# A change to a kernel

A Trainium2 kernel in raw Bass. Each change is traced through the code before it is run; then its result is given, and at the end why.

## The inputs

The reference program's inputs, by name, type and shape:

~~~text
x: float32 [64, 256, 256]
ctx_1024: float32 [64, 120, 256]
g_xattn: float32 [2]
g_ffn: float32 [2]
L0_xattn_Wq: float32 [1024, 256]
L0_xattn_Wk: float32 [1024, 256]
L0_xattn_Wv: float32 [1024, 256]
L0_xattn_Wo: float32 [256, 1024]
L0_xattn_bo: float32 [256]
L0_ffn_gate_w: float32 [256, 8]
L0_ffn_gate_b: float32 [8]
L0_ffn_expert_w: float32 [8, 256, 256]
L0_ffn_expert_b: float32 [8, 256]
L1_xattn_wq: float32 [256, 256]
L1_xattn_bq: float32 [256]
L1_xattn_wk: float32 [256, 256]
L1_xattn_bk: float32 [256]
L1_xattn_wv: float32 [256, 256]
L1_xattn_bv: float32 [256]
L1_xattn_wo: float32 [256, 256]
L1_xattn_bo: float32 [256]
L1_ffn_router_indices: int32 [512, 2]
L1_ffn_routing_weights: float32 [512, 8]
L1_ffn_gate_up_proj: float32 [8, 256, 512]
L1_ffn_gate_up_proj_bias: float32 [8, 512]
L1_ffn_down_proj: float32 [8, 256, 256]
L1_ffn_down_proj_bias: float32 [8, 256]
~~~

## The kernel

This version passes the check below. Parts that the changes do not touch are left out, as marked.

~~~python
from contextlib import ExitStack
import concourse.bass as bass
from concourse import mybir
F32 = mybir.dt.float32
F32R = mybir.dt.float32r
I32 = mybir.dt.int32
ALU = mybir.AluOpType
ACT = mybir.ActivationFunctionType
AX_X = mybir.AxisListType.X
P = 128
B, S, D = 64, 256, 256
NK = 120
T = S // P
KD = D // P
H = 16
DH0, DH1 = 64, 16
# ... lines 17 to 23 stand in the diff
EPS = 1e-5
THRESHOLD = 0.1
SWIGLU_ALPHA, LIMIT = 1.702, 7.0
# ... lines 27 to 55 stand in the diff
def fills(bank, j):
    return [job for job in JOBS if BANK[job] == bank and 0 <= j + AHEAD[job[0][0]] < B]
BEFORE = [{j: sum(len(fills(bank, u)) for u in range(-1, j)) for j in range(-1, B + 2)} for bank in range(NG)]
X_K, X_V, X_Q, X_MAX, X_MAXT = ([(name, c) for c in range(n)] for name, n in (
# ... lines 60 to 65 stand in the diff
    return [(name, k, batch[name[0]]) for name, k in ORDER if batch[name[0]] is not None]
class Signal:
    def __init__(self, sem, per):
        self.sem, self.per = sem, per
    def wait(self, eng, i, k):
        value = i * self.per + k
        if isinstance(value, int) and value <= 0:
            return
        eng.wait_ge(self.sem, value)
class Ring:
    def __init__(self, banks, filled, emptied):
        self.banks, self.filled, self.emptied = banks, filled, emptied
    def bank(self, job):
        return self.banks[BANK[job]]
    def count(self, i, job):
        bank, ahead = BANK[job], AHEAD[job[0][0]]
# ... lines 82 to 88 left out
    def to_fill(self, eng, i, job, *used):
        jobs = job if isinstance(job, list) else [job]
        for job in jobs:
            self.reached(eng, self.emptied, job, self.count(i, job) - 1)
        self.all_empty(eng, i, [u for u in used if BANK[u] not in [BANK[job] for job in jobs]])
    def full(self, eng, i, job):
        self.reached(eng, self.filled, job, self.count(i, job))
    def empty(self, eng, i, job):
        self.reached(eng, self.emptied, job, self.count(i, job))
    def all_empty(self, eng, i, jobs):
        for bank in range(NG):
            last = [job for job in jobs if BANK[job] == bank]
            if last:
                self.empty(eng, i, max(last, key=lambda job: (-AHEAD[job[0][0]], JOBS.index(job))))
    def has_filled(self, ins, job):
        ins.then_inc(self.filled[BANK[job]], 1)
    def has_emptied(self, ins, job):
        ins.then_inc(self.emptied[BANK[job]], 1)
def flamingo_stack(nc, x, ctx, gates, wq, wk, wv, wo, bo, gate_b, ew, eb, w1, w1k, w1v, bqkv1, bo1,
                   router_idx, router_w, gu, gu_b, dn, dn_b, out):
    es = ExitStack()
    with es:
        def sb(name, shape, dt=F32):
            return es.enter_context(nc.sbuf_tensor(name, shape, dt))
        def pb(name):
            return es.enter_context(nc.psum_tensor(name, [P, 512], F32))
        def sem(name):
            return es.enter_context(nc.semaphore(name))
        def signal(name, per=1):
            return Signal(sem(name), per)
# ... lines 119 to 125 left out
        w1k_s, w1v_s = sb("w1k_s", [P, KD, D]), sb("w1v_s", [P, KD, D])
        eb3 = sb("eb3", [P, D], F32R)
        stage = (wk_s, wv_s)
        def w1q_s(n):
            return w1_s[n][:, 0:KD * D].rearrange("p (k n) -> p k n", k=KD)
        def w1o_s(n):
# ... lines 132 to 139 stand in the diff
        bqkv1_s = sb("bqkv1_s", [P, 3, KD])
        neg_half, eps = sb("neg_half", [P, TT]), sb("eps", [P, T])
        x_in = sb("x_in", [P, T, D])
        x_res = sb("x_res", [P, T, D])
        x_st6, x_mv, x_rstd = sb("x_st6", [P, T, 6]), sb("x_mv", [P, T, 2]), sb("x_rstd", [P, 2, T])
        xT = pair("xT", [P, KD, S])
        q = pair("q", [P, NPAIR, S])
        kT = pair("kT", [P, NPAIR, NK])
        kmx, half = sb("kmx", [P, NPAIR, 2, NK], F32R), sb("half", [P, 2])
        vx = sb("vx", [P, H, P])
        x_nm, x_nmT = sb("x_nm", [P, T, P]), sb("x_nmT", [P, S], F32R)
        xn = sb("xn", [P, T, D])
        ctx_in, ctxT = sb("ctx_in", [NK, D]), sb("ctxT", [P, KD, NK])
        prob = sb("prob", [NK, 2, 2, 2, S])
        an, inv = sb("an", [P, 3, S]), sb("inv", [64, 2, 2 * S])
        x1 = sb("x1", [P, T, D])
# ... lines 156 to 159 left out
        wT = sb("wT", [P, S], F32R)
        q1 = pair("q1", [P, KD, S])
        k1 = pair("k1", [P, KD, NK])
        kbd1 = pair("kbd1", [P, KD, HR1, NK])
        VX1 = H * P + 4 * DH1 + P
        vx1 = sb("vx1", [P, VX1])
# ... lines 166 to 179 stand in the diff
        split_hi, split_lo = sem("split_hi"), sem("split_lo")
        gate_zeroed = sem("gate_zeroed")
        tanh_done, const_done, setup_done = sem("tanh_done"), sem("const_done"), sem("setup_done")
        ring = Ring(g_banks, [sem(f"filled{n}") for n in range(NG)], [sem(f"emptied{n}") for n in range(NG)])
        x_loaded, ctx_loaded, ctx1_loaded = (signal("x_loaded", 16), signal("ctx_loaded", 16),
                                             signal("ctx1_loaded", 16))
        x_stats, x_rs, x_resd, x_normed = (signal("x_stats", 2), signal("x_rs", 2), signal("x_resd"),
                                           signal("x_normed"))
        x_hi = signal("x_hi", 7)
        x_kmx = signal("x_kmx", 2)
        x_scored, x_probs, x_mixed = (signal("x_scored", QUADS), signal("x_probs", QUADS),
                                      signal("x_mixed", NPAIR))
        x_logged, y_logged = signal("x_logged", NPAIR), signal("y_logged", 2)
        x_recip, x_attn = signal("x_recip", NPAIR), signal("x_attn", NPAIR)
        x_out_in, x_made = signal("x_out_in"), signal("x_made")
        y_out_in, y_made = signal("y_out_in"), signal("y_made")
        x_attn_hi, x_attn_lo = signal("x_attn_hi", NPAIR), signal("x_attn_lo", NPAIR)
        y_stats, y_rs, y_resd, y_normed = (signal("y_stats", 4), signal("y_rs", 4), signal("y_resd"),
                                           signal("y_normed", 2))
# ... lines 199 to 207 stand in the diff
        (m_norm, m_rs, m_coef, m_tr, m_trc, m_up, m_gate, m_upc, m_sig, m_inter, m_down, m_acc, m_stored, m_glu) = (
            sem(n) for n in ("m_norm", "m_rs", "m_coef", "m_tr", "m_trc", "m_up", "m_gate", "m_upc", "m_sig",
                             "m_inter", "m_down", "m_acc", "m_stored", "m_glu"))
        x_rows = x.rearrange("b (t p) d -> b p t d", p=P)
        out_rows = out.rearrange("b (t p) d -> b p t d", p=P)
        def flat(a):
            return a.rearrange("p k n -> p (k n)")
# ... lines 215 to 217 left out
        xmT = vx1[:, 0:KD * NTOK].rearrange("p (k n) -> p k n", k=KD)
# ... lines 219 to 226 left out
        rw_s, idx_s, idx_f = sb("rw_s", [P, TT, NE]), sb("idx_s", [P, TT, 2], I32), sb("idx_f", [P, TT, 2])
        gu_b_s, expert_no = sb("gu_b_s", [P, NE, KD, 2]), sb("expert_no", [P, NE])
# ... lines 229 to 244 left out
        splits = [(flat(wq), flat(wq_s[0][:]), flat(wq_s[1][:])), (flat(wo), flat(wo_s[0][:]), flat(wo_s[1][:]))]
        splits += [(ew[:, k, :], ew_s[0][:, k, :], ew_s[1][:, k, :]) for k in range(KD)]
        splits += [(w1, w1_s[0][:], w1_s[1][:])]
        NSPLIT = len(splits)
# ... lines 249 to 256 stand in the diff
        def _(sp):
# ... lines 258 to 279 stand in the diff
            sp.dma_start(w1k_s[:], w1k).then_inc(last_in, 16)
            sp.dma_start(w1v_s[:], w1v).then_inc(last_in, 16)
            sp.wait_ge(split_lo, NSPLIT)
            sp.dma_start(wk_s[:], wk).then_inc(last_in, 16)
            sp.dma_start(wv_s[:], wv).then_inc(last_in, 16)
            def y_out(i, _):
                y_made.wait(sp, i, 1)
                sp.dma_start(out_rows[i], y_x3[:]).then_inc(y_stored.sem, 16)
            run(sp, {"z_out": y_out})
            sp.wait_ge(y_stored.sem, 16 * B)
            for b in range(NTOK // S):
                sp.dma_start(xm[:, b * T:(b + 1) * T, :], out_rows[b]).then_inc(m_in, 16)
            sp.wait_ge(m_zeroed, 1)
            sp.dma_start(eb_s[0:NE, :], dn_b).then_inc(m_in, 16)
            for e in range(NE):
                if e >= 2:
                    sp.wait_ge(m_up, KD * (e - 1))
                sp.dma_start(gu_s[e % 2], gu[e]).then_inc(m_gu_in[e % 2], 16)
                if e >= 2:
                    sp.wait_ge(m_down, e)
                sp.dma_start(dn_s[e % 2][:], dn[e]).then_inc(m_dn_in[e % 2], 16)
            sp.wait_ge(m_acc, 1 + NE)
            for b in range(NTOK // S):
                sp.dma_start(out_rows[b], xm[:, b * T:(b + 1) * T, :]).then_inc(m_stored, 16)
            sp.wait_ge(m_stored, 16 * (NTOK // S))
        @block.gpsimd
        def _(pool):
            g = nc.gpsimd
            for tile, value in ((ident, 0.0), (own_head, 1.0), (x_nm, 0.0), (y_nm, 0.0), (neg_half, -0.5), (eps, EPS), (y_x3, 0.0), (vx1, 0.0)):
                g.memset(tile[:], value).then_inc(const_done, 1)
            g.iota(expert_no[:], pattern=[[1, NE]], base=0, channel_multiplier=0,
                   allow_small_or_imprecise_dtypes=True).then_inc(const_done, 1)
            g.memset(vx[:], 1.0).then_inc(const_done, 1)
            pool.wait_ge(const_done, ZEROED)
# ... lines 314 to 323 stand in the diff
                stats.wait(pool, i, k_stats)
                g.tensor_tensor(rs[:, 0, :], mv[:, :, 1], eps[:], ALU.add).then_inc(done.sem, 1)
                done.wait(pool, i, k + 1)
                g.tensor_tensor(rs[:, 1, :], rs[:, 0, :], neg_half[:, 0:T], ALU.pow).then_inc(done.sem, 1)
            def n_norm(i, _):
                rstd(x_mv, x_rstd, x_stats, 2, x_rs, 0, i)
            def n_res(i, _):
                x_loaded.wait(pool, i, 16)
                x_made.wait(pool, i, 0)
# ... lines 333 to 336 left out
            def y_stat3(i, _):
                rstd(y_mv, y_rstd, y_stats, 4, y_rs, 2, i)
            def y_res(i, _):
                y_stored.wait(pool, i, 0)
                g.tensor_tensor(y_x3[:], x1[:], bo1_tg[:].unsqueeze(1).broadcast_to([P, T, D]),
                                ALU.add).then_inc(y_resd.sem, 1)
# ... lines 343 to 353 stand in the diff
                g.tensor_tensor(kmx[:, 4 * c:4 * c + 4, :, :],
                                kT[0][:, 4 * c:4 * c + 4, :].bitcast(F32).unsqueeze(2).broadcast_to([P, 4, 2, NK]),
                                half[:].unsqueeze(1).unsqueeze(3).broadcast_to([P, 4, 2, NK]),
                                ALU.mult).then_inc(x_kmx.sem, 1)
# ... lines 358 to 368 left out
            pool.wait_ge(m_rs, 1)
            g.tensor_tensor(m_rstd[:, 1, :], m_rstd[:, 0, :], neg_half[:], ALU.pow).then_inc(m_rs, 1)
            g.memset(m_cT, 0.0).then_inc(m_rs, 1)
        @block.scalar
# ... lines 373 to 387 stand in the diff
                a.copy(gate_s[n][:, :, 0:NE],
                       w1_s[n][:, 2 * KD * D:].rearrange("p (k n) -> p k n", k=KD))
            a.copy(ident_r[0:64, :], ident[0:64, 0:NPAIR])
            a.copy(ident_r[64:128, :], ident[64:128, 64:64 + NPAIR]).then_inc(setup_done, 1)
            def hi_of(done, i, job, cols, dst):
                ring.full(act, i, job)
                a.copy(dst, ring.bank(job)[:, 0:cols]).then_inc(done.sem, 1)
# ... lines 395 to 406 left out
            def p_load(i, _):
# ... lines 408 to 418 left out
            def biased_hi(i, job, cols, dst, b):
                ring.full(act, i, job)
                for m in range(KD):
                    last = a.activation(dst[:, m, :], ring.bank(job)[:, m * cols:(m + 1) * cols], ACT.Identity,
                                        bias=bqkv1_s[:, b, m:m + 1])
                last.then_inc(y_hi.sem, 1)
            def y_k(i, _):
                y_kmask.wait(act, i, 0)
                biased_hi(i, Y_K, NK, k1[0], 1)
            def y_q(i, _):
                biased_hi(i, Y_Q, S, q1[0], 0)
            def y_v(i, _):
                ring.full(act, i, Y_V)
                v_rows = ring.bank(Y_V)[0:NK, 0:D].rearrange("p (j s d) -> p j s d", s=2, d=DH1)
                for slot in range(2):
                    last = a.copy(vx1_rows[0:NK, :, slot, DH1 * slot:DH1 * (slot + 1)], v_rows[:, :, slot, :])
                ring.has_emptied(last, Y_V)
            def y_gate(i, _):
# ... lines 437 to 439 left out
            def y_lg(i, _):
                ring.empty(act, i, Y_LG)
                a.activation(lg, lg, ACT.Exp).then_inc(y_exp.sem, 1)
            def y_wt(i, _):
                ring.full(act, i, Y_WT)
                for r in (EB_ROWS[0], EB_ROWS[2]):
                    last = a.copy(wT[r:r + NE, :], ring.bank(Y_WT)[0:NE, 0:S])
                last.then_inc(y_wt_hi.sem, 1)
            def x_maxt_copy(i, t):
                ring.full(act, i, X_MAXT[t])
                ring.has_emptied(a.copy(x_nmT[:, t * P:(t + 1) * P], ring.bank(X_MAXT[t])[:, 0:P]), X_MAXT[t])
# ... lines 451 to 464 stand in the diff
                a.activation(dst, dst, ACT.Exp, scale=-1.0).then_inc(inverted.sem, 1)
            def x_pv(i, p):
                x_mixed.wait(act, i, p + 1)
# ... lines 468 to 483 stand in the diff
                x_made.wait(act, i, 1)
# ... lines 485 to 495 stand in the diff
            for n in range(KD * NE):
                act.wait_ge(m_gate, n + 1)
                if n >= 1:
                    act.wait_ge(m_inter, n)
                a.activation(m_s, m_g, ACT.Sigmoid, scale=SWIGLU_ALPHA).then_inc(m_sig, 1)
        @block.tensor
        def _(pe):
            t_ = nc.tensor
            pe.wait_ge(setup_done, SET_UP)
            pe.wait_ge(const_done, CONST)
            pe.wait_ge(split_lo, NSPLIT)
# ... lines 507 to 519 left out
            def both(parts, *at):
                return parts[0][at], parts[1][at]
            ALL = slice(None)
            def transposes(job, src, normed, k_normed):
                def step(i, _):
                    normed.wait(pe, i, k_normed)
                    ring.to_fill(pe, i, job)
                    for k in range(KD):
                        for t in range(T):
                            ins = t_.transpose(ring.bank(job)[:, k * S + t * P:k * S + (t + 1) * P],
                                               src[:, t, k * P:(k + 1) * P], ident[:])
                    ring.has_filled(ins, job)
                return step
            def ctx_transposes(job, src, loaded):
                def step(i, _):
                    loaded.wait(pe, i, 16)
                    ring.to_fill(pe, i, job)
                    for k in range(KD):
                        ins = t_.transpose(ring.bank(job)[:, k * NK:(k + 1) * NK], src[:, k * P:(k + 1) * P],
                                           ident[0:NK, 0:NK])
                    ring.has_filled(ins, job)
# ... lines 541 to 560 left out
            def x_max(i, n):
                t, c = n // 2, n % 2
                x_kmx.wait(pe, i, c + 1)
                ring.to_fill(pe, i, X_MAX[2 * n:2 * n + 2], *X_Q[2 * c:2 * c + 2])
                for job, pairs in zip(X_MAX[2 * n:2 * n + 2], ((0, 1), (2, 3))):
                    for u in pairs:
# ... lines 567 to 586 stand in the diff
                for u in range(2):
                    cols, p = slice(u * S, (u + 1) * S), 2 * g + u
                    for a, b in ((0, 0), (1, 0), (0, 1)):
                        for o in range(2):
                            rows = slice(64 * o, 64 * o + 64)
                            t_.matmul(scores[0:NK, o, cols], keys(rows, p)[a], queries(rows, p)[b],
                                      start=a + b == 0, stop=False)
                    for o in range(2):
                        rows = slice(64 * o, 64 * o + 64)
                        ins = t_.matmul(scores[0:NK, o, cols], ident_r[rows, p:p + 1].broadcast_to([64, NK]),
                                        nmT[rows, :], start=False, stop=True)
                return ins
            def x_st(i, g):
                ring.all_empty(pe, i, X_MAXT)
                if g >= 1:
# ... lines 602 to 613 stand in the diff
                    ring.all_empty(pe, i, X_V)
                if p >= 2:
                    x_attn.wait(pe, i, p - 1)
                elif p == 1:
                    y_made.wait(pe, i - 1, 0)
                for o in range(2):
                    ins = t_.matmul(pv[p % 2][:, o * S:(o + 1) * S], vx[0:NK, 2 * p + o, :], prob[:, p // 2 % 2, o, p % 2, :],
                                    start=True, stop=True)
# ... lines 622 to 641 stand in the diff
                if c == 0:
                    x_attn.wait(pe, i, NPAIR)
                x_attn_lo.wait(pe, i, k0 + 4)
                ins = products(pv[0][:, t * D:(t + 1) * D],
                               [(both(q, ALL, k, slice(t * P, (t + 1) * P)), both(wo_s, ALL, k, ALL))
                                for k in range(k0, k0 + 4)], first=k0 == 0, last=k0 == 4)
                if c == 3:
                    ins.then_inc(x_out_in.sem, 1)
            def y_k(i, _):
# ... lines 651 to 655 left out
            def y_v(i, _):
# ... lines 657 to 659 left out
            def y_gate(i, _):
# ... lines 661 to 669 left out
            def y_wt(i, _):
# ... lines 671 to 681 left out
            def y_ffn(i, j):
# ... lines 683 to 688 left out
            def y_q(i, _):
# ... lines 690 to 722 left out
            pe.wait_ge(m_trc, KD + 1)
            pe.wait_ge(m_in, 16 * (NTOK // S + 1))
# ... lines 725 to 751 left out
        def _(dve):
# ... lines 753 to 761 left out
            for n in range(NSPLIT):
                dve.wait_ge(split_hi, n + 1)
                v.tensor_tensor(splits[n][2], staged(n), splits[n][1].bitcast(F32), ALU.subtract).then_inc(split_lo, 1)
            dve.wait_ge(tanh_done, 1)
            v.tensor_scalar(bo_tg[:], bo_tg[:], tg[:, 0:1], None, ALU.mult).then_inc(setup_done, 1)
            v.tensor_scalar(bo1_tg[:], bo1_tg[:], tg[:, 1:2], None, ALU.mult).then_inc(setup_done, 1)
            v.memset(x_nmT[:].bitcast(F32), 0.0).then_inc(setup_done, 1)
            v.memset(y_nmT[:].bitcast(F32), 0.0).then_inc(setup_done, 1)
# ... lines 770 to 786 left out
            def n_stat(i, _):
                x_loaded.wait(dve, i, 16)
                statistics(x_in, x_st6, x_mv, x_stats)
            def n_norm(i, _):
                x_rs.wait(dve, i, 2)
                normalise(x_in, x_mv, x_rstd, xn, x_normed)
            def p_stat(i, _):
                x_made.wait(dve, i, 1)
                statistics(x1, y_st6, y_mv, y_stats)
            def p_norm(i, _):
                y_rs.wait(dve, i, 2)
                normalise(x1, y_mv, y_rstd, xn, y_normed)
            def y_stat3(i, _):
                ring.all_empty(dve, i, Y_FFN[6:8])
                statistics(x1, y_st6, y_mv, y_stats)
            def y_norm3(i, _):
                y_rs.wait(dve, i, 4)
                normalise(x1, y_mv, y_rstd, xn, y_normed)
            def lo_of(done, k, i, job, cols, dst, hi):
                done.wait(dve, i, k)
                ring.has_emptied(v.tensor_tensor(dst, ring.bank(job)[:, 0:cols], hi.bitcast(F32), ALU.subtract), job)
            def x_tr(i, _):
# ... lines 809 to 827 stand in the diff
            def y_tr(job, k):
                return lambda i, _: lo_of(y_hi, k, i, job, KD * S, flat(yT[1][:]), flat(yT[0][:]))
            def biased_lo(i, k, job, cols, parts, b):
                y_hi.wait(dve, i, k)
                for m in range(KD):
                    ins = v.scalar_tensor_tensor(out=parts[1][:, m, :], in0=ring.bank(job)[:, m * cols:(m + 1) * cols],
                                                 scalar=bqkv1_s[:, b, m:m + 1], in1=parts[0][:, m, :].bitcast(F32),
                                                 op0=ALU.add, op1=ALU.subtract)
                ring.has_emptied(ins, job)
            def y_k(i, _):
                y_kmask.wait(dve, i, 0)
# ... lines 839 to 858 stand in the diff
                done = y_gated
                ring.full(dve, i, Y_LG)
                logits = ring.bank(Y_LG)[:, 0:T * P].rearrange("p (t e) -> p t e", t=T)[:, :, 0:NE]
                v.tensor_reduce(lg_n[:, 0, :], logits, AX_X, ALU.max, negate=True).then_inc(done.sem, 1)
                done.wait(dve, i, 1)
                ring.has_emptied(v.tensor_tensor(lg, logits, over_experts(lg_n[:, 0, :]), ALU.add), Y_LG)
                ring.empty(dve, i, Y_LG)
                y_exp.wait(dve, i, 1)
                v.tensor_reduce(lg_n[:, 1, :], lg, AX_X, ALU.add).then_inc(done.sem, 1)
                done.wait(dve, i, 2)
                v.reciprocal(lg_n[:, 2, :], lg_n[:, 1, :]).then_inc(done.sem, 1)
                done.wait(dve, i, 3)
                v.tensor_tensor(lg, lg, over_experts(lg_n[:, 2, :]), ALU.mult).then_inc(done.sem, 1)
                done.wait(dve, i, 4)
                v.scalar_tensor_tensor(out=lg, in0=lg, scalar=THRESHOLD, in1=lg,
                                       op0=ALU.is_ge, op1=ALU.mult).then_inc(done.sem, 1)
                done.wait(dve, i, 5)
                v.tensor_reduce(lg_n[:, 1, :], lg, AX_X, ALU.add).then_inc(done.sem, 1)
                done.wait(dve, i, 6)
                v.scalar_tensor_tensor(out=lg_n[:, 3, :], in0=lg_n[:, 1, :], scalar=0.0, in1=lg_n[:, 1, :],
                                       op0=ALU.is_equal, op1=ALU.add).then_inc(done.sem, 1)
                done.wait(dve, i, 7)
                v.reciprocal(lg_n[:, 2, :], lg_n[:, 3, :]).then_inc(done.sem, 1)
                done.wait(dve, i, 8)
                v.scalar_tensor_tensor(out=lg, in0=lg, scalar=tg[:, 2:3], in1=over_experts(lg_n[:, 2, :]),
                                       op0=ALU.mult, op1=ALU.mult).then_inc(done.sem, 1)
            def y_wt(i, _):
# ... lines 886 to 892 left out
            def y_ffn(i, j):
# ... lines 894 to 905 left out
            def y_attn_split(i, m):
                y_attn_hi.wait(dve, i, m + 1)
                v.scalar_tensor_tensor(out=q1[1][:, m, :], in0=an[:, m, :], scalar=bqkv1_s[:, 2, m:m + 1],
                                       in1=q1[0][:, m, :].bitcast(F32), op0=ALU.add,
                                       op1=ALU.subtract).then_inc(y_attn_lo.sem, 1)
            def x_out(i, c):
                if c == 3:
# ... lines 913 to 929 stand in the diff
                ins = v.bn_stats(m_st6[:, t, :], xm[:, t, :])
            ins.then_inc(m_norm, 1)
            dve.wait_ge(m_norm, 1)
# ... lines 933 to 935 left out
            v.tensor_copy(idx_f[:], idx_s[:]).then_inc(m_coef, 1)
            dve.wait_ge(m_coef, 1)
            n = 1
            for t in range(TT):
# ... lines 940 to 944 left out
                v.scalar_tensor_tensor(out=coef[:, :, t], in0=rw_s[:, t, :], scalar=tg[:, 3:4], in1=coef_k[:],
                                       op0=ALU.mult, op1=ALU.mult).then_inc(m_coef, 1)
# ... lines 947 to 953 left out
            def add_down(t, scalar):
                dst, src = xm[:, t, :], scores[:, t // 2, (t % 2) * D:(t % 2 + 1) * D]
# ... lines 956 to 969 left out
            for e in range(NE):
                if e >= 2:
                    dve.wait_ge(m_down, e)
                for m in range(KD):
                    n = KD * e + m
                    banks = (xg, yg)[m]
# ... lines 976 to 983 left out
                    v.tensor_tensor(m_g, m_g, m_s, ALU.mult).then_inc(m_glu, 1)
                    dve.wait_ge(m_glu, n + 1)
                    v.tensor_tensor(inter[e % 2][:, m, :], m_g, m_u, ALU.mult).then_inc(m_inter, 1)
# ... lines 987 to 990 left out
def kernel(**inputs):
# ... lines 992 to 997 left out
    def rows(w):
# ... lines 999 to 1001 left out
    w1 = _np.concatenate([rows(a[n]).reshape(P, -1) for n in ("L1_xattn_wq", "L1_xattn_wo", "L0_ffn_gate_w")], 1)
# ... lines 1003 to 1031 left out
~~~

## The check

Each version is built for the chip and then run in the instruction-level simulator with its race detector on. The run must end, and the outputs must be finite and agree with the reference within bounds. A version can fail by a data race, a semaphore race, a deadlock, NaN or inf, wrong values, a read of memory that it has not written, or a refusal by the build. The simulator fills memory that was never written with NaN and refuses most reads of bytes that still belong to an earlier tile.

## Change 1, to the kernel above

~~~diff
--- before.py
+++ after.py
@@ -17,7 +17,9 @@
 INNER = H * DH0
 NPAIR = H // 2
 QUADS = H // 4
-HR1 = 64 // DH1
+HR1 = 32 // DH1
+HPM = P // DH1
+ROWS4 = 4
 NE = 8
 NTOK = 512
 TT = NTOK // P
@@ -27,29 +29,28 @@
 SCALE0, SCALE1 = DH0 ** -0.5, DH1 ** -0.5
 ORDER = (
     ("x_st", 0), ("y_ffn", 0), ("n_load", 0), ("y_k", 0), ("z_hi", 1), ("y_ffn", 1), ("y_v", 0), ("z_out", 0),
-    ("x_st", 1), ("x_pv", 0), ("x_mul", 0), ("y_ffn", 2), ("x_pv", 1), ("x_mul", 1), ("x_hi", 0), ("y_ffn", 3), ("n_stat", 0),
-    ("x_st", 2), ("x_pv", 2), ("x_mul", 2), ("x_hi", 1), ("y_ffn", 4), ("n_ctx", 0), ("n_norm", 0), ("x_pv", 3), ("x_mul", 3),
-    ("x_hi", 2), ("y_ffn", 5), ("n_tr", 0), ("p_load", 0),
-    ("x_st", 3), ("x_pv", 4), ("x_mul", 4), ("x_hi", 3), ("y_ffn", 6), ("x_pv", 5), ("x_mul", 5), ("x_hi", 4), ("y_ffn", 7),
-    ("y_stat3", 0), ("x_pv", 6), ("x_mul", 6), ("x_hi", 5), ("y_norm3", 0), ("n_k", 0), ("n_k", 1), ("x_pv", 7), ("x_mul", 7),
-    ("x_hi", 6), ("n_v", 0), ("y_tr3", 0), ("n_v", 1), ("x_hi", 7), ("y_q", 0), ("x_out", 0), ("x_out", 1), ("y_res", 0),
-    ("y_max", 0), ("x_out", 2), ("y_max", 1), ("x_out", 3), ("y_max", 2), ("n_q", 0), ("y_maxt", 0), ("y_max", 3), ("n_q", 1),
-    ("y_maxt", 1), ("n_q", 2), ("x_made", 0),
-    ("y_st", 0), ("n_q", 3), ("n_res", 0), ("p_stat", 0), ("n_max", 0),
-    ("y_st", 1), ("y_pv", 0), ("n_max", 1), ("p_norm", 0), ("y_pv", 1), ("p_tr2", 0),
-    ("y_st", 2), ("y_pv", 2), ("n_max", 2), ("p_gate", 0), ("y_pv", 3), ("y_mul", 0), ("n_maxt", 0), ("n_max", 3), ("p_lg", 0),
-    ("y_st", 3), ("y_pv", 4), ("p_ctx", 0), ("y_hi", 0), ("y_pv", 5), ("n_maxt", 1), ("p_wt", 0), ("y_pv", 6), ("y_pv", 7),
-    ("y_mul", 1), ("p_eb", 0),
+    ("x_st", 1), ("x_pv", 0), ("x_mul", 0), ("y_ffn", 2), ("x_pv", 1), ("x_mul", 1), ("x_hi", 0), ("y_ffn", 3),
+    ("n_stat", 0), ("x_st", 2), ("x_pv", 2), ("x_mul", 2), ("x_hi", 1), ("y_ffn", 4), ("n_ctx", 0), ("n_norm", 0),
+    ("x_pv", 3), ("x_mul", 3), ("x_hi", 2), ("y_ffn", 5), ("n_tr", 0), ("p_load", 0), ("x_st", 3), ("x_pv", 4),
+    ("x_mul", 4), ("x_hi", 3), ("y_ffn", 6), ("x_pv", 5), ("x_mul", 5), ("x_hi", 4), ("y_ffn", 7), ("y_stat3", 0),
+    ("x_pv", 6), ("x_mul", 6), ("x_hi", 5), ("y_norm3", 0), ("n_k", 0), ("n_k", 1), ("x_pv", 7), ("x_mul", 7),
+    ("x_hi", 6), ("n_v", 0), ("y_tr3", 0), ("n_v", 1), ("x_hi", 7), ("y_q", 0), ("x_out", 0), ("x_out", 1),
+    ("y_res", 0), ("y_max", 0), ("x_out", 2), ("x_out", 3), ("n_q", 0), ("y_max", 1), ("y_maxt", 0), ("n_q", 1),
+    ("y_maxt", 1), ("n_q", 2), ("x_made", 0), ("y_st", 0), ("n_q", 3), ("n_res", 0), ("p_stat", 0), ("n_max", 0),
+    ("n_max", 1), ("y_pv", 0), ("p_norm", 0), ("p_tr2", 0), ("y_pv", 1), ("y_st", 1), ("y_mul", 0), ("n_max", 2),
+    ("p_gate", 0), ("n_maxt", 0), ("n_max", 3), ("p_lg", 0), ("y_pv", 2), ("p_ctx", 0), ("y_hi", 0), ("n_maxt", 1),
+    ("p_wt", 0), ("y_pv", 3), ("y_mul", 1), ("p_eb", 0),
 )
 AHEAD = {"n": 1, "x": 0, "p": 0, "y": -1, "z": -2}
 FILLS = ("n_ctx", "n_tr", "n_k", "n_v", "n_q", "n_max", "n_maxt", "p_tr2", "p_gate", "p_lg", "p_ctx", "p_wt", "p_eb",
-         "y_k", "y_v", "y_ffn", "y_tr3", "y_q", "y_max", "y_maxt")
+         "y_pv", "y_k", "y_v", "y_ffn", "y_tr3", "y_q", "y_max", "y_maxt")
 NG = 4
 def ring_jobs():
     jobs = []
     for name, k in ORDER:
         if name in FILLS:
-            jobs += [(name, 2 * k + o) for o in range(2)] if name[2:] == "max" else [(name, k)]
+            each = {"n_max": 2, "y_max": ROWS4}.get(name, 1)
+            jobs += [(name, each * k + o) for o in range(each) if name != "y_pv" or k % 2 == 0]
     return jobs
 JOBS = ring_jobs()
 BANK = {job: at % NG for at, job in enumerate(JOBS)}
@@ -60,6 +61,7 @@
     ("n_k", 2), ("n_v", 2), ("n_q", 4), ("n_max", 8), ("n_maxt", 2)))
 X_CTX, X_TR, Y_TR2, Y_GATE, Y_LG, Y_CTX, Y_WT, Y_EB, Y_K, Y_V, Y_TR3, Y_Q = ((name, 0) for name in (
     "n_ctx", "n_tr", "p_tr2", "p_gate", "p_lg", "p_ctx", "p_wt", "p_eb", "y_k", "y_v", "y_tr3", "y_q"))
+Y_PV = [("y_pv", 0), ("y_pv", 2)]
 Y_FFN, Y_MAX, Y_MAXT = ([(name, j) for j in range(n)] for name, n in (("y_ffn", 8), ("y_max", 8), ("y_maxt", 2)))
 def steps(x, y, n, p, z):
     batch = {"x": x, "y": y, "n": n, "p": p, "z": z}
@@ -132,8 +134,8 @@
             return w1_s[n][:, KD * D:2 * KD * D].rearrange("p (k n) -> p k n", k=KD)
         gate_s = pair("gate", [P, KD, P])
         ident = sb("ident", [P, P])
-        ident_r = sb("ident_r", [P, NPAIR], F32R)
-        own_head, own_row = sb("own_head", [P, 2 * HR1]), sb("own_row", [P, HR1])
+        ident_r, ident_y = sb("ident_r", [P, NPAIR], F32R), sb("ident_y", [P, KD * HR1], F32R)
+        own_head, own_row = sb("own_head", [P, HPM]), sb("own_row", [P, HR1])
         tg = sb("tg", [P, 4])
         bo_tg, bo1_tg = sb("bo_tg", [P, D]), sb("bo1_tg", [P, D])
         gate_b_s = sb("gate_b_s", [NE, 1])
@@ -166,14 +168,12 @@
         y_nm, y_nmT = sb("y_nm", [P, T, P]), sb("y_nmT", [P, S], F32R)
         y_x3 = sb("y_x3", [P, T, D])
         eb_s = y_x3[:, 0, :]
-        def head1(p, o):
-            return 2 * HR1 * (p // HR1) + HR1 * o + p % HR1
         vx1_rows = vx1[:, 0:2 * H * DH1].rearrange("p (j s c) -> p j s c", s=2, c=2 * DH1)
         ones1 = vx1[:, 2 * H * DH1:2 * H * DH1 + 4 * DH1].rearrange("p (s c) -> p s c", s=2)
         g_banks = [pb(f"g{n}") for n in range(NG)]
         xg, yg = g_banks[0:2], g_banks[2:4]
-        scores = es.enter_context(nc.psum_tensor("scores", [P, 2, 512], F32))
-        pv = [pb("pv0"), pb("pv1")]
+        scores = es.enter_context(nc.psum_tensor("scores", [P, ROWS4, 512], F32))
+        pv = [scores[:, 2, :], scores[:, 3, :]]
         stage_in = [sem("stage_in0"), sem("stage_in1")]
         small_in = sem("small_in")
         last_in = sem("last_in")
@@ -199,9 +199,8 @@
         y_hi, y_kmask = signal("y_hi", 4), signal("y_kmask", 1)
         y_gated, y_exp, y_wt_hi = signal("y_gated", 9), signal("y_exp"), signal("y_wt_hi")
         y_acc = signal("y_acc", NE)
-        y_scored, y_probs, y_mixed = (signal("y_scored", QUADS), signal("y_probs", QUADS),
-                                      signal("y_mixed", NPAIR))
-        y_recip, y_attn = signal("y_recip", 2), signal("y_attn", 2)
+        y_scored, y_probs, y_mixed = signal("y_scored", KD), signal("y_probs", QUADS), signal("y_mixed", QUADS)
+        y_recip = signal("y_recip", 2)
         y_attn_hi, y_attn_lo = signal("y_attn_hi", 2), signal("y_attn_lo", 2)
         y_stored = signal("y_stored", 16)
         m_in, m_zeroed, m_gu_in, m_dn_in = sem("m_in"), sem("m_zeroed"), [sem(f"m_gu_in{r}") for r in range(2)], [sem(f"m_dn_in{r}") for r in range(2)]
@@ -249,8 +248,7 @@
         def staged(n):
             return flat(stage[n % 2][:])[:, 0:splits[n][0].shape[1]]
         EB_ROWS = (0, 32, 64)
-        SMALL = 16 * 15
-        W1O, ROWS1 = slice(KD * D, 2 * KD * D), (0, 2, 1, 3)
+        SMALL = 16 * 11
         ZEROED, CONST = 10, 15
         SET_UP = 6
         @block.sync
@@ -258,22 +256,12 @@
             for n in range(NSPLIT):
                 if n >= 2:
                     sp.wait_ge(split_lo, n - 1)
-                if n == NSPLIT - 1:
-                    for b in range(4):
-                        sp.dma_start(staged(n)[32 * b:32 * b + 32, W1O], w1[32 * ROWS1[b]:32 * ROWS1[b] + 32, W1O]).then_inc(
-                            stage_in[n % 2], 16)
-                    for cols in (slice(0, W1O.start), slice(W1O.stop, w1.shape[1])):
-                        sp.dma_start(staged(n)[:, cols], w1[:, cols]).then_inc(stage_in[n % 2], 16)
-                else:
-                    sp.dma_start(staged(n), splits[n][0]).then_inc(stage_in[n % 2], 16)
+                sp.dma_start(staged(n), splits[n][0]).then_inc(stage_in[n % 2], 16)
                 if n == 0:
                     for dst, src in ((tg, gates), (bo_tg, bo), (bo1_tg, bo1)):
                         sp.dma_start(dst[:], src.partition_broadcast(P)).then_inc(small_in, 16)
-                    for dst, src in ((gate_b_s, gate_b), (bqkv1_s[:, 0:2, :], bqkv1[:, 0:2, :]), (rw_s, router_w), (idx_s, router_idx), (gu_b_s, gu_b)):
+                    for dst, src in ((gate_b_s, gate_b), (bqkv1_s[:], bqkv1), (rw_s, router_w), (idx_s, router_idx), (gu_b_s, gu_b)):
                         sp.dma_start(dst[:], src).then_inc(small_in, 16)
-                    for b in range(4):
-                        sp.dma_start(bqkv1_s[32 * b:32 * b + 32, 2, :],
-                                     bqkv1[32 * ROWS1[b]:32 * ROWS1[b] + 32, 2, :]).then_inc(small_in, 16)
                     sp.wait_ge(const_done, ZEROED)
                     for r in EB_ROWS:
                         sp.dma_start(eb_s[r:r + NE, :], eb).then_inc(small_in, 16)
@@ -314,10 +302,10 @@
             g.affine_select(out=ident[:], in_=ident[:], compare_op=ALU.not_equal, fill=1.0, base=0,
                             pattern=[[-1, P]], channel_multiplier=1).then_inc(const_done, 1)
             g.affine_select(out=own_head[:], in_=own_head[:], compare_op=ALU.is_ge, fill=0.0, base=0,
-                            pattern=[[-DH1, 2 * HR1]], channel_multiplier=1).then_inc(const_done, 1)
+                            pattern=[[-DH1, HPM]], channel_multiplier=1).then_inc(const_done, 1)
             pool.wait_ge(const_done, ZEROED + 2)
             g.affine_select(out=own_head[:], in_=own_head[:], compare_op=ALU.is_ge, fill=0.0, base=DH1 - 1,
-                            pattern=[[DH1, 2 * HR1]], channel_multiplier=-1).then_inc(const_done, 1)
+                            pattern=[[DH1, HPM]], channel_multiplier=-1).then_inc(const_done, 1)
             for slot in range(2):
                 g.memset(ones1[:, slot, DH1 * slot:DH1 * (slot + 1)], 1.0).then_inc(const_done, 1)
             def rstd(mv, rs, stats, k_stats, done, k, i):
@@ -343,11 +331,9 @@
             def y_k(i, _):
                 ring.empty(pool, i, Y_K)
                 for part in range(2):
-                    for m in range(KD):
-                        last = g.tensor_tensor(
-                            kbd1[part][:, m, :, :],
-                            k1[part][:, m, :].bitcast(F32).unsqueeze(1).broadcast_to([P, HR1, NK]),
-                            own_row[:].unsqueeze(2).broadcast_to([P, HR1, NK]), ALU.mult)
+                    last = g.tensor_tensor(
+                        kbd1[part][:], k1[part][:].bitcast(F32).unsqueeze(2).broadcast_to([P, KD, HR1, NK]),
+                        own_row[:].unsqueeze(1).unsqueeze(3).broadcast_to([P, KD, HR1, NK]), ALU.mult)
                 last.then_inc(y_kmask.sem, 1)
             def x_k(i, c):
                 x_hi.wait(pool, i, 2 + c)
@@ -373,15 +359,17 @@
         def _(act):
             a = nc.scalar
             for n in range(NSPLIT):
-                act.wait_ge(stage_in[n % 2], 16 * (n // 2 + (6 if n == NSPLIT - 1 else 1)))
+                act.wait_ge(stage_in[n % 2], 16 * (n // 2 + 1))
                 a.copy(splits[n][1], staged(n)).then_inc(split_hi, 1)
             act.wait_ge(small_in, SMALL)
             a.activation(tg[:], tg[:], ACT.Tanh).then_inc(tanh_done, 1)
             a.preload_act_table_set('natural_log_exp_and_others')
             act.wait_ge(const_done, CONST)
             a.copy(eb3[:], eb_s)
-            for o in range(2):
-                a.copy(own_row[64 * o:64 * o + 64, :], own_head[64 * o:64 * o + 64, HR1 * o:HR1 * (o + 1)])
+            for j in range(ROWS4):
+                rows = slice(32 * j, 32 * j + 32)
+                a.copy(own_row[rows, :], own_head[rows, HR1 * j:HR1 * (j + 1)])
+                a.copy(ident_y[rows, :], ident[rows, 32 * j:32 * j + KD * HR1])
             act.wait_ge(split_lo, NSPLIT)
             act.wait_ge(gate_zeroed, 2)
             for n in range(2):
@@ -451,14 +439,20 @@
             def y_maxt_copy(i, t):
                 ring.full(act, i, Y_MAXT[t])
                 ring.has_emptied(a.copy(y_nmT[:, t * P:(t + 1) * P], ring.bank(Y_MAXT[t])[:, 0:P]), Y_MAXT[t])
-            def st(scored, used, probs, scale):
-                def step(i, g):
-                    scored.wait(act, i, g + 1)
-                    if g >= 2:
-                        used.wait(act, i, 2 * g - 2)
-                    a.activation(prob[:, g % 2].rearrange("p o u s -> p (o u s)"),
-                                 scores[0:NK].rearrange("p o c -> p (o c)"), ACT.Exp, scale=scale).then_inc(probs.sem, 1)
-                return step
+            def exp(e, banks, scale, done):
+                a.activation(prob[:, e % 2].rearrange("p o u s -> p (o u s)"),
+                             scores[0:NK, banks, :].rearrange("p o c -> p (o c)"), ACT.Exp, scale=scale).then_inc(done.sem, 1)
+            def x_st(i, g):
+                x_scored.wait(act, i, g + 1)
+                if g >= 2:
+                    x_mixed.wait(act, i, 2 * g - 2)
+                exp(g, slice(0, 2), SCALE0, x_probs)
+            def y_st(i, m):
+                y_scored.wait(act, i, m + 1)
+                for e in (2 * m, 2 * m + 1):
+                    if e >= 2:
+                        y_mixed.wait(act, i, e - 1)
+                    exp(e, slice(e % 2 * 2, e % 2 * 2 + 2), SCALE1, y_probs)
             def invert(sums, dst, logged, inverted, i, k):
                 a.activation(dst, sums, ACT.Ln).then_inc(logged.sem, 1)
                 logged.wait(act, i, k)
@@ -468,16 +462,16 @@
                 if p >= 2:
                     x_attn.wait(act, i, p - 1)
                 invert(pv[p % 2][64:128, :], inv[:, p % 2, :], x_logged, x_recip, i, p + 1)
-            def y_pv(i, p):
-                if p % 4 == 3:
-                    m = p // 4
-                    y_mixed.wait(act, i, p + 1)
-                    invert(pv[m][64:128, :], inv[:, m, :], y_logged, y_recip, i, m + 1)
+            def y_pv(i, e):
+                if e % 2 == 1:
+                    m = e // 2
+                    ring.full(act, i, Y_PV[m])
+                    invert(ring.bank(Y_PV[m])[64:128, :], inv[:, m, :], y_logged, y_recip, i, m + 1)
             def x_attn_split(i, p):
                 x_attn.wait(act, i, p + 1)
                 a.copy(q[0][:, p, :], an[:, p % 3, :]).then_inc(x_attn_hi.sem, 1)
             def y_attn_split(i, m):
-                y_attn.wait(act, i, m + 1)
+                ring.empty(act, i, Y_PV[m])
                 a.activation(q1[0][:, m, :], an[:, m, :], ACT.Identity,
                              bias=bqkv1_s[:, 2, m:m + 1]).then_inc(y_attn_hi.sem, 1)
             def x_made_(i, _):
@@ -485,11 +479,11 @@
             run(act, {"n_load": n_load, "p_load": p_load, "n_tr": x_tr, "n_ctx": x_ctx, "n_k": x_k, "n_v": x_v,
                       "n_q": x_q, "p_tr2": y_tr(Y_TR2), "p_ctx": y_ctx, "y_k": y_k, "y_v": y_v, "p_gate": y_gate, "p_lg": y_lg,
                       "p_wt": y_wt, "y_tr3": y_tr(Y_TR3), "y_q": y_q, "n_maxt": x_maxt_copy, "y_maxt": y_maxt_copy,
-                      "x_st": st(x_scored, x_mixed, x_probs, SCALE0), "y_st": st(y_scored, y_mixed, y_probs, SCALE1),
+                      "x_st": x_st, "y_st": y_st,
                       "x_pv": x_pv, "y_pv": y_pv, "x_hi": x_attn_split, "y_hi": y_attn_split, "z_hi": y_attn_split, "x_made": x_made_})
             for k in range(KD):
                 act.wait_ge(m_tr, k + 1)
-                a.copy(xmT[:, k, :], pv[k][:]).then_inc(m_trc, 1)
+                a.copy(xmT[:, k, :], pv[k]).then_inc(m_trc, 1)
             act.wait_ge(m_tr, KD + 1)
             act.wait_ge(m_rs, 3)
             a.copy(m_cT[0:NE, :], xg[0][0:NE, :]).then_inc(m_trc, 1)
@@ -567,20 +561,23 @@
                         ins = t_.matmul(ring.bank(job)[:, u % 2 * 2 * NK:(u % 2 + 1) * 2 * NK],
                                         q[0][:, 4 * c + u, t * P:(t + 1) * P], flat(kmx[:, 4 * c + u]), start=True, stop=True)
                     ring.has_filled(ins, job)
-            def y_max(i, n):
-                t, m = n // 2, n % 2
+            def y_max(i, t):
+                jobs = Y_MAX[ROWS4 * t:ROWS4 * (t + 1)]
                 y_kmask.wait(pe, i, 1)
-                ring.to_fill(pe, i, Y_MAX[2 * n:2 * n + 2], Y_Q)
-                for o in range(2):
-                    rows, job = slice(64 * o, 64 * o + 64), Y_MAX[2 * n + o]
-                    ring.has_filled(t_.matmul(ring.bank(job)[:, 0:HR1 * NK], q1[0][rows, m, t * P:(t + 1) * P],
-                                            flat(kbd1[0][rows, m, :, :]), start=True, stop=True), job)
+                ring.to_fill(pe, i, jobs, Y_Q)
+                for m in range(KD):
+                    for j in range(ROWS4):
+                        rows = slice(32 * j, 32 * j + 32)
+                        ins = t_.matmul(ring.bank(jobs[j])[:, m * HR1 * NK:(m + 1) * HR1 * NK],
+                                        q1[0][rows, m, t * P:(t + 1) * P], flat(kbd1[0][rows, m, :, :]), start=True, stop=True)
+                        if m == KD - 1:
+                            ring.has_filled(ins, jobs[j])
             def x_maxt_in_(i, t):
                 ring.to_fill(pe, i, X_MAXT[t], *X_MAX[4 * t:4 * t + 4])
                 ins = t_.transpose(ring.bank(X_MAXT[t])[:, 0:P], x_nm[:, t, :], ident[:])
                 ring.has_filled(ins, X_MAXT[t])
             def y_maxt_in_(i, t):
-                ring.to_fill(pe, i, Y_MAXT[t], *Y_MAX[4 * t:4 * t + 4])
+                ring.to_fill(pe, i, Y_MAXT[t], *Y_MAX[ROWS4 * t:ROWS4 * (t + 1)])
                 ins = t_.transpose(ring.bank(Y_MAXT[t])[:, 0:P], y_nm[:, t, :], ident[:])
                 ring.has_filled(ins, Y_MAXT[t])
             def scores_of_quad(g, keys, queries, nmT):
@@ -602,12 +599,24 @@
                     x_probs.wait(pe, i, g)
                 scores_of_quad(g, lambda rows, p: both(kT, rows, p, ALL),
                                lambda rows, p: both(q, rows, p, ALL), x_nmT).then_inc(x_scored.sem, 1)
-            def y_st(i, g):
+            def y_st(i, m):
                 ring.all_empty(pe, i, Y_MAXT)
-                if g >= 1:
-                    y_probs.wait(pe, i, g)
-                scores_of_quad(g, lambda rows, p: both(kbd1, rows, p // HR1, p % HR1, ALL),
-                               lambda rows, p: both(q1, rows, p // HR1, ALL), y_nmT).then_inc(y_scored.sem, 1)
+                if m == 0:
+                    y_made.wait(pe, i, 0)
+                else:
+                    y_probs.wait(pe, i, 2)
+                for h in range(HR1):
+                    cols = slice(h * S, (h + 1) * S)
+                    for a, b in ((0, 0), (1, 0), (0, 1)):
+                        for j in range(ROWS4):
+                            rows = slice(32 * j, 32 * j + 32)
+                            t_.matmul(scores[0:NK, j, cols], kbd1[a][rows, m, h, :], q1[b][rows, m, :],
+                                      start=a + b == 0, stop=False)
+                    for j in range(ROWS4):
+                        rows, c = slice(32 * j, 32 * j + 32), HR1 * m + h
+                        ins = t_.matmul(scores[0:NK, j, cols], ident_y[rows, c:c + 1].broadcast_to([32, NK]),
+                                        y_nmT[rows, :], start=False, stop=True)
+                ins.then_inc(y_scored.sem, 1)
             def x_pv(i, p):
                 x_probs.wait(pe, i, p // 2 + 1)
                 if p == 0:
@@ -622,20 +631,18 @@
                 ins.then_inc(x_mixed.sem, 1)
             def x_made_(i, _):
                 x_made.wait(pe, i, 1)
-            def y_pv(i, p):
-                m, j = p // HR1, p % HR1
-                y_probs.wait(pe, i, p // 2 + 1)
-                if p == 0:
-                    ring.empty(pe, i, Y_V)
-                if p == 4:
-                    y_made.wait(pe, i, 0)
-                slot, cols = j % 2, slice(j // 2 * S, (j // 2 + 1) * S)
-                for row, weights in ((0, lambda o: vx1_rows[0:NK, head1(p, o) // 2, slot, :]),
-                                     (64, lambda o: ones1[0:NK, slot, :])):
-                    for o in range(2):
-                        at = row + 2 * DH1 * o
-                        ins = t_.matmul(pv[m][at:at + 2 * DH1, cols], weights(o), prob[:, p // 2 % 2, o, p % 2, :],
-                                        start=slot == 0, stop=slot == 1)
+            def y_pv(i, e):
+                job, half = Y_PV[e // 2], e % 2
+                y_probs.wait(pe, i, e + 1)
+                if half == 0:
+                    ring.to_fill(pe, i, job, Y_V)
+                for h in range(HR1):
+                    for row, weights in ((0, lambda o: vx1_rows[0:NK, 2 * e + o, h, :]),
+                                         (64, lambda o: ones1[0:NK, h, :])):
+                        for o in range(2):
+                            at = row + 32 * o
+                            ins = t_.matmul(ring.bank(job)[at:at + 32, half * S:(half + 1) * S], weights(o),
+                                            prob[:, half, o, h, :], start=h == 0, stop=h == HR1 - 1)
                 ins.then_inc(y_mixed.sem, 1)
             def x_out(i, c):
                 t, k0 = c // 2, (c % 2) * 4
@@ -809,19 +816,19 @@
                 lo_of(x_hi, 1, i, X_TR, KD * S, flat(xT[1][:]), flat(xT[0][:]))
             def x_k(i, c):
                 lo_of(x_hi, 2 + c, i, X_K[c], 4 * NK, flat(kT[1][:, 4 * c:4 * c + 4, :]), flat(kT[0][:, 4 * c:4 * c + 4, :]))
-            def normalised(pvo, k, dst, attn):
+            def normalised(pvo, k, dst):
                 for o in range(2):
                     cols = slice(o * S, (o + 1) * S)
                     ins = v.tensor_tensor(dst[64 * o:64 * o + 64, :], pvo[0:64, cols], inv[:, k, cols], ALU.mult)
-                ins.then_inc(attn.sem, 1)
+                return ins
             def x_mul(i, p):
                 x_recip.wait(dve, i, p + 1)
                 if p >= 3:
                     x_attn_lo.wait(dve, i, p - 2)
-                normalised(pv[p % 2], p % 2, an[:, p % 3, :], x_attn)
+                normalised(pv[p % 2], p % 2, an[:, p % 3, :]).then_inc(x_attn.sem, 1)
             def y_mul(i, m):
                 y_recip.wait(dve, i, m + 1)
-                normalised(pv[m], m, an[:, m, :], y_attn)
+                ring.has_emptied(normalised(ring.bank(Y_PV[m]), m, an[:, m, :]), Y_PV[m])
             def x_q(i, c):
                 lo_of(x_hi, 4 + c, i, X_Q[c], 2 * S, flat(q[1][:, 2 * c:2 * c + 2, :]),
                       flat(q[0][:, 2 * c:2 * c + 2, :]))
@@ -839,20 +846,18 @@
                 biased_lo(i, 2, Y_K, NK, k1, 1)
             def y_q(i, _):
                 biased_lo(i, 4, Y_Q, S, q1, 0)
-            def maxima(max_job, nm, heads):
-                def step(i, n):
-                    t, c = n // 2, n % 2
-                    for o in range(2):
-                        job = max_job[2 * n + o]
-                        ring.full(dve, i, job)
-                        ring.has_emptied(v.tensor_reduce(
-                            heads(nm[:, t, :], c, o), ring.bank(job)[:, 0:4 * NK].rearrange("p (h n) -> p h n", h=4),
-                            AX_X, ALU.max, negate=True), job)
-                return step
-            def x_heads(nm, c, j):
-                return nm.rearrange("p (o k) -> p k o", o=2)[:, 4 * c + 2 * j:4 * c + 2 * j + 2, :]
-            def y_heads(nm, m, o):
-                return nm[:, 64 * o + 4 * m:64 * o + 4 * m + 4]
+            def maxima(job, heads):
+                ring.full(dve, *job)
+                ring.has_emptied(v.tensor_reduce(heads, ring.bank(job[1])[:, 0:4 * NK].rearrange("p (h n) -> p h n", h=4),
+                                                 AX_X, ALU.max, negate=True), job[1])
+            def x_max(i, n):
+                t, c = n // 2, n % 2
+                by_pair = x_nm[:, t, :].rearrange("p (o k) -> p k o", o=2)
+                for j in range(2):
+                    maxima((i, X_MAX[2 * n + j]), by_pair[:, 4 * c + 2 * j:4 * c + 2 * j + 2, :])
+            def y_max(i, t):
+                for j in range(ROWS4):
+                    maxima((i, Y_MAX[ROWS4 * t + j]), y_nm[:, t, 32 * j:32 * j + KD * HR1])
             def over_experts(a):
                 return a.unsqueeze(2).broadcast_to([P, T, NE])
             def y_gate(i, _):
@@ -913,17 +918,17 @@
                     x_resd.wait(dve, i, 1)
                     y_resd.wait(dve, i, 0)
                     x_out_in.wait(dve, i, 1)
-                    v.scalar_tensor_tensor(out=flat(x1[:]), in0=pv[0][:], scalar=tg[:, 0:1], in1=flat(x_res[:]),
+                    v.scalar_tensor_tensor(out=flat(x1[:]), in0=pv[0], scalar=tg[:, 0:1], in1=flat(x_res[:]),
                                            op0=ALU.mult, op1=ALU.add).then_inc(x_made.sem, 1)
             def y_out(i, _):
                 y_resd.wait(dve, i, 1)
                 y_out_in.wait(dve, i, 1)
-                v.scalar_tensor_tensor(out=flat(y_x3[:]), in0=pv[1][:], scalar=tg[:, 1:2], in1=flat(y_x3[:]),
+                v.scalar_tensor_tensor(out=flat(y_x3[:]), in0=pv[1], scalar=tg[:, 1:2], in1=flat(y_x3[:]),
                                        op0=ALU.mult, op1=ALU.add).then_inc(y_made.sem, 1)
             run(dve, {"n_stat": n_stat, "n_norm": n_norm, "p_stat": p_stat, "p_norm": p_norm, "y_stat3": y_stat3,
                       "y_norm3": y_norm3, "n_tr": x_tr, "n_k": x_k, "n_q": x_q,
                       "x_mul": x_mul, "y_mul": y_mul, "p_tr2": y_tr(Y_TR2, 1), "y_tr3": y_tr(Y_TR3, 3), "y_k": y_k, "y_q": y_q,
-                      "n_max": maxima(X_MAX, x_nm, x_heads), "y_max": maxima(Y_MAX, y_nm, y_heads), "p_lg": y_gate, "p_wt": y_wt,
+                      "n_max": x_max, "y_max": y_max, "p_lg": y_gate, "p_wt": y_wt,
                       "p_eb": y_eb, "y_ffn": y_ffn, "y_hi": y_attn_split, "z_hi": y_attn_split, "x_out": x_out, "z_out": y_out})
             dve.wait_ge(m_in, 16 * (NTOK // S + 1))
             for t in range(TT):
~~~

### Trace

1. The hunks in order, no judgement yet.
   - Constants: HR1 becomes 2, HPM = 8, ROWS4 = 4.
   - ORDER and FILLS: four `y_pv` steps, two `y_max`, two `y_st`; `"y_pv"` joins FILLS. `ring_jobs` makes four jobs per `y_max` and one per even `y_pv`. `Y_PV` is named.
   - SBUF: `ident_y` added, `own_head` [P, 8]; `head1` removed.
   - PSUM: `scores` is [P, 4, 512]; `pv` is its banks 2 and 3.
   - Signals: `y_scored` per 2, `y_mixed` per 4, `y_attn` removed.
   - Loads: SMALL = 16*11; the permuted loads of w1 and bqkv1 go.
   - GPSIMD: the selects use HPM; `y_k` builds kbd1 in one operation per part.
   - ScalarE: stage wait, `own_row`/`ident_y` copies, `exp`, `x_st`, `y_st`, `y_pv`, `y_attn_split`.
   - TensorE: `y_max`, `y_st`, `y_pv`.
   - VectorE: `normalised`, `y_mul`, `maxima`, and `pv[n]` without `[:]`.

2. PSUM space: four ring banks plus four of `scores` make 8 banks of 2 KiB, which is what the Trainium skill's PSUM page gives per partition. It fits exactly.

3. Setup counts. Small loads are 3 + 5 + 3 = 11, times 16 equals SMALL. Each staged load is one DMA, so the wait `16 * (n // 2 + 1)` matches. `ident_y[32j+r, c]` copies `ident[32j+r, 32j+c]` for 4 columns and is written by ScalarE before `setup_done`. `own_row[rows, h]` takes column 2j+h of `own_head`, which is the head of partition 32j+16h. Closed.

4. Head numbering. In chunk m, row group j, column half h, the head is 8m+2j+h. `exp(e, ...)` puts bank j = 2*(e%2)+o into `prob[:, e % 2, o, h]`. `y_pv` uses `vx1_rows[0:NK, 2 * e + o, h, :]`, and 2e+o = 4m+2half+o is head//2. Output partition 32o+16h, moved by `normalised` to 64*half, gives natural feature order. So removing the ROWS1 permutation is consistent. `y_max` writes 480 columns per bank, and `y_nm` column 32j+2m+h matches `ident_y`. Values agree.

5. Does `y_st(0)` write banks 2 and 3 while someone still reads `pv`? Bank 2: the PE step `x_made.wait(pe, i, 1)` precedes it, which follows VectorE's read in `x_out`. Bank 3: the x use ended by `x_attn.wait(pe, i, NPAIR)`, and the z use by `y_made.wait(pe, i, 0)`, value y, meaning batches 0 to y-1 are made. Banks 0 and 1: `x_pv` waited for x_probs 4. `y_st(1)` waits for `y_probs` 2, both exps over all four banks. `x_st(0)` and `z_out` of the next iteration follow `y_pv(3)`, which waits y_probs 4. Closed. The row tiles write four different banks, so the skill's rule against different row tiles in one bank is kept.

6. prob reuse: exp e=2 waits y_mixed 1, e=3 waits 2; `y_pv(0)` and `y_pv(1)` stand before `y_st(1)` on PE. No cycle from that pair alone.

7. Accumulation in `y_pv`: at h=0 each of quadrants 0, 32, 64, 96 gets `start=True`, at h=1 it stops. Half 1 clears the bits again, not the data, after half 0 has finished its sums. Closed.

8. Ring bookkeeping for Y_PV. JOBS index by hand: y_max(0) takes 18-21, n_q0 22, y_max(1) 23-26, y_maxt0 27, n_q1 28, y_maxt1 29, n_q2 30, n_q3 31, n_max0 32-33, n_max1 34-35, `("y_pv", 0)` 36, p_tr2 37, n_max2 38-39, p_gate 40. So Y_PV[0] sits in bank 0, and p_gate is that bank's next job. BEFORE and JOBS count Y_PV as a fill.
   ScalarE's consumer is `ring.full(act, i, Y_PV[m])`, a wait on `filled[0]`. Who increments `filled[0]` for it? The only line that does so is `has_filled`, `ins.then_inc(self.filled[BANK[job]], 1)`. PE's `y_pv` calls `ring.to_fill(pe, i, job, Y_V)` for half 0 and ends with `ins.then_inc(y_mixed.sem, 1)`; no `has_filled(ins, job)` stands in it, for half 0 or half 1. The hunk prints the whole function up to `def x_out`.

9. Can another increment satisfy the wait? At y = 0, with n and p present, bank 0 in that iteration holds jobs 0, 4, 8, ..., 32, nine fills, and Y_PV[0] should be the tenth. PE supplies nine, so `filled[0]` is one short of the count wanted. The next fill of bank 0 is p_gate, whose body is left out. As a ring job it should wait, through `to_fill`, for `emptied[0]` to include Y_PV[0]. That increment comes only from `y_mul`: `ring.has_emptied(normalised(...), Y_PV[m])`, after `y_recip.wait(dve, i, m + 1)`. `y_recip` comes from ScalarE's `invert`, behind the very `ring.full` that is short.

10. Following the queues: ScalarE stops in `y_pv(1)` on `filled[0]`. PE runs `y_pv(1)`, whose exps e=0 and 1 are done, then `y_st(1)`, whose y_probs 2 is met, then stands at or before p_gate. VectorE stops in `y_mul(0)` on `y_recip`. ScalarE never reaches the exps of `y_st(1)`, so `y_pv(2)` cannot get y_probs 3. Nothing else raises `filled[0]`. The `reached` and `count` bodies are among the left-out lines, but these are unchanged and know no `y_pv` exception in print.

11. Remaining places: `y_attn_split` on ScalarE uses `ring.empty(act, i, Y_PV[m])`, raised by `y_mul`, consistent in itself. `q1` and `kbd1` slices at starts 0, 32, 64, 96 are legal row groups.

12. Weighing: layout, banks, prob reuse and setup counts close. The missing fill increment for Y_PV is met on every schedule at the first y batch, and it stops ScalarE, VectorE and PE in a ring of waits. The forecast is a hang.

Verdict before the run: it deadlocks (chance of passing: 4 in 100).

### Result

The version deadlocked.

~~~text
DeadlockException: Deadlock detected!
simulate(): machine quiescent with 27 timeline(s) still parked — deadlock:
  core 0 I-2300: parked on SemWait { wait: SyncWait { sync_type: semaphore, id: 114, ant_name: Some("emptied0"), wait_mode: sem_ge_imm, wait_value: Some(21), wait_reg: None }, receive_overhead_ns: 12 }
  core 0 I-242: parked on SemWait { wait: SyncWait { sync_type: semaphore, id: 115, ant_name: Some("emptied1"), wait_mode: sem_ge_imm, wait_value: Some(24), wait_reg: None }, receive_overhead_ns: 35 }
  core 0 I-4928: parked on SemWait { wait: SyncWait { sync_type: semaphore, id: 153, ant_name: Some("y_recip"), wait_mode: sem_ge_imm, wait_value: Some(1), wait_reg: None }, receive_overhead_ns: 7 }
[cut]
~~~

## Trying a fix

Steps 8 to 10 found it. The `y_recip` 1 wait is `y_mul`'s on VectorE; `emptied0` 21 fits the next fill, likely p_gate, behind Y_PV[0]; `emptied1` 24 fits batch 1's `y_k` on GPSIMD. The message is cut. `has_filled` must follow half 1.

~~~diff
--- before.py
+++ after.py
@@ -200,5 +200,5 @@
         y_gated, y_exp, y_wt_hi = signal("y_gated", 9), signal("y_exp"), signal("y_wt_hi")
         y_acc = signal("y_acc", NE)
-        y_scored, y_probs, y_mixed = signal("y_scored", KD), signal("y_probs", QUADS), signal("y_mixed", QUADS)
+        y_scored, y_probs, y_mixed = signal("y_scored", KD), signal("y_probs", QUADS), signal("y_mixed", KD)
         y_recip = signal("y_recip", 2)
         y_attn_hi, y_attn_lo = signal("y_attn_hi", 2), signal("y_attn_lo", 2)
@@ -451,6 +451,6 @@
                 y_scored.wait(act, i, m + 1)
                 for e in (2 * m, 2 * m + 1):
-                    if e >= 2:
-                        y_mixed.wait(act, i, e - 1)
+                    if e == 2:
+                        y_mixed.wait(act, i, 1)
                     exp(e, slice(e % 2 * 2, e % 2 * 2 + 2), SCALE1, y_probs)
             def invert(sums, dst, logged, inverted, i, k):
@@ -644,5 +644,8 @@
                             ins = t_.matmul(ring.bank(job)[at:at + 32, half * S:(half + 1) * S], weights(o),
                                             prob[:, half, o, h, :], start=h == 0, stop=h == HR1 - 1)
-                ins.then_inc(y_mixed.sem, 1)
+                if half == 0:
+                    ins.then_inc(y_mixed.sem, 1)
+                else:
+                    ring.has_filled(ins, job)
             def x_out(i, c):
                 t, k0 = c // 2, (c % 2) * 4
~~~

Each Y_PV job now raises `filled` once, on its last matmul. Each instruction keeps one increment, so `y_mixed` counts half 0 only: 2 per batch. Exp 2 waits for its first; exp 3 is covered because ScalarE's `y_pv(1)` already waited in `ring.full` before `y_st(1)`. The risks are an unseen use of `y_mixed` in left-out lines and a race that the hang hid; both seem smaller than the evidence for the repair. Chance of passing: 84 in 100.

The patched version passed the check.

The run confirms that no fault remains that the check finds; the patched version was not run on a chip. The patch cures the fault. It gives up the separate `y_mixed` signal for half 1: exp 3 now leans on ScalarE's program order, with `("y_pv", 1)` before `("y_st", 1)` in ORDER. Naming `p_gate` as the parked fill and "an unseen use of `y_mixed`" touch left-out lines, and both are marked as such.

## Why change 1 failed

The rule comes from the code: a wait needs an increment, and a job counted in `JOBS` must raise `filled` once. In the passing kernel the sums lay in `pv`, outside the ring, and ScalarE waited on `y_mixed`, which PE's `y_pv` did raise. A chip would hang too; the Trainium skill's hang page names unsatisfiable semaphore waits as a cause.

The trace in hindsight. Steps 8 to 10 decided it, and they hold. The nine fills before job 36 in step 9 agree with the run: with 4 and 7 from the two iterations before, they make 20, so `Y_PV[0]` is fill 21 of its bank. Step 10's open point, whether PE stops at or before `p_gate`, is likely settled: 21 is the value `p_gate` needs. Steps 9 and 10 rested on the left-out `p_gate`, `reached` and `count` bodies. The pass of the patched version bears out step 12, that layout, banks, prob reuse and setup counts close, as far as the check sees.

To carry over. When a result moves into a counted ring, check that its producer raises the ring's filled semaphore once per job, and that the signal it used before is recounted for every remaining waiter.
